# Reordered prologue and early hidden-layer schedule across the scalar, vector and tensor engines, with adjusted semaphore counts, in a raw-semaphore ternary FFN kernel

A Trainium2 kernel in raw Bass, reviewed for correctness before it was run.

## The reference

~~~python
import numpy as np
import jax
import jax.numpy as jnp
def _softmax(x, axis=-1):
    return jax.nn.softmax(x, axis=axis)
def _gelu(x):
    return jax.nn.gelu(x, approximate=True)
def _silu(x):
    return jax.nn.silu(x)
def _sigmoid(x):
    return jax.nn.sigmoid(x)
def _layernorm(x, axis=-1, eps=1e-05):
    m = jnp.mean(x, axis=axis, keepdims=True)
    v = jnp.var(x, axis=axis, keepdims=True)
    return (x - m) / jnp.sqrt(v + eps)
def _scatter_add(tgt, idx, src, axis=0):
    return tgt.at[idx].add(src)
def _segment_sum(src, seg, n):
    return jax.ops.segment_sum(src, seg, n)
kernel_name = 'mk_adaln_ffn_d1_seqx_r8_ff8b64'
def setup_inputs(seed: int=0):
    np.random.seed(seed)
    _w = jnp.asarray
    def _rec_inputs():
        import jax
        import jax.numpy as jnp
        _rk = jax.random.key(seed)
        x = -7.109e-05 + 0.9999 * jax.random.normal(jax.random.fold_in(_rk, 1), (32, 32, 256), jnp.float32)
        _lenS = 32 - jax.random.randint(jax.random.fold_in(_rk, 7), (32,), 0, max(1, 32 // 4) + 1, jnp.int32)
        _lenS2 = 32 - jax.random.randint(jax.random.fold_in(_rk, 8), (32,), 0, max(1, 32 // 4) + 1, jnp.int32)
        itok_B_1_198 = jax.random.randint(jax.random.fold_in(_rk, 11), (32,), 1, 199, jnp.int32)
        return (x, itok_B_1_198)
    x, itok_B_1_198 = _rec_inputs()
    def _L0_cond_setup():
        import jax, jax.numpy as jnp
        import numpy as np
        B, C, T = (128, 32, 256)
        S, D = (200, 32)
        key = jax.random.key(seed)
        k1, k2, k3 = jax.random.split(key, 3)
        x = jax.random.normal(k1, (B, C, T), dtype=jnp.float32)
        conditions = jax.random.randint(k2, (B,), 0, S, dtype=jnp.int64)
        weights = jax.random.normal(k3, (S, C, D), dtype=jnp.float32) / jnp.sqrt(jnp.float32(C))
        return {'x': x, 'conditions': conditions, 'weights': weights}
    _L0_cond_all = _L0_cond_setup()
    _L0_cond_in = {k: v for k, v in _L0_cond_all.items() if k in ('weights',)}
    del _L0_cond_all
    def _L0_ffn_setup():
        import jax, jax.numpy as jnp
        import numpy as np
        EPS = 1e-08
        def _rmsnorm(x, g):
            return g * (x * jax.lax.rsqrt(jnp.mean(x * x, axis=-1, keepdims=True) + EPS))
        def _act_quant(x):
            scale = 127.0 / jnp.clip(jnp.max(jnp.abs(x), axis=-1, keepdims=True), 0.0001, None)
            y = jnp.clip(jnp.round(x * scale), -128, 127) / scale
            return x + jax.lax.stop_gradient(y - x)
        def _ternary_quant(w):
            s = jnp.mean(jnp.abs(w))
            wq = jnp.round(jnp.tanh(w / (s + EPS))) * jnp.arctanh(s)
            return w + jax.lax.stop_gradient(wq - w)
        def _linear_bit(x, w, g):
            xq = _act_quant(_rmsnorm(x, g))
            wq = _ternary_quant(w)
            return jnp.einsum('bsd,od->bso', xq, wq)
        key = jax.random.key(seed)
        k = jax.random.split(key, 4)
        B, S, D, H = (4, 256, 256, 1024)
        std_up = float(np.sqrt(2.0 / (D + H)))
        std_dn = float(np.sqrt(2.0 / (H + D)))
        return {'x': jax.random.normal(k[0], (B, S, D), dtype=jnp.float32), 'w1': jax.random.normal(k[1], (H, D), dtype=jnp.float32) * std_up, 'g1': jnp.ones((D,), dtype=jnp.float32), 'w2': jax.random.normal(k[2], (H, D), dtype=jnp.float32) * std_up, 'g2': jnp.ones((D,), dtype=jnp.float32), 'w3': jax.random.normal(k[3], (D, H), dtype=jnp.float32) * std_dn, 'g3': jnp.ones((H,), dtype=jnp.float32)}
    _L0_ffn_all = _L0_ffn_setup()
    _L0_ffn_in = {k: v for k, v in _L0_ffn_all.items() if k in ('w1', 'g1', 'w2', 'g2', 'w3', 'g3')}
    del _L0_ffn_all
    return {'x': x, 'itok_B_1_198': itok_B_1_198, 'L0_cond_weights': _L0_cond_in['weights'], 'L0_ffn_w1': _L0_ffn_in['w1'], 'L0_ffn_g1': _L0_ffn_in['g1'], 'L0_ffn_w2': _L0_ffn_in['w2'], 'L0_ffn_g2': _L0_ffn_in['g2'], 'L0_ffn_w3': _L0_ffn_in['w3'], 'L0_ffn_g3': _L0_ffn_in['g3']}
def reference(x, itok_B_1_198, L0_cond_weights, L0_ffn_w1, L0_ffn_g1, L0_ffn_w2, L0_ffn_g2, L0_ffn_w3, L0_ffn_g3):
    import jax
    import jax.numpy as jnp
    def _L0_cond_ref(x, conditions, weights):
        import jax, jax.numpy as jnp
        import numpy as np
        B, C, T = (128, 32, 256)
        S, D = (200, 32)
        w = weights[conditions]
        return jnp.einsum('bct,bcd->bdt', x, w)
    def _L0_ffn_ref(x, w1, g1, w2, g2, w3, g3):
        import jax, jax.numpy as jnp
        import numpy as np
        EPS = 1e-08
        def _rmsnorm(x, g):
            return g * (x * jax.lax.rsqrt(jnp.mean(x * x, axis=-1, keepdims=True) + EPS))
        def _act_quant(x):
            scale = 127.0 / jnp.clip(jnp.max(jnp.abs(x), axis=-1, keepdims=True), 0.0001, None)
            y = jnp.clip(jnp.round(x * scale), -128, 127) / scale
            return x + jax.lax.stop_gradient(y - x)
        def _ternary_quant(w):
            s = jnp.mean(jnp.abs(w))
            wq = jnp.round(jnp.tanh(w / (s + EPS))) * jnp.arctanh(s)
            return w + jax.lax.stop_gradient(wq - w)
        def _linear_bit(x, w, g):
            xq = _act_quant(_rmsnorm(x, g))
            wq = _ternary_quant(w)
            return jnp.einsum('bsd,od->bso', xq, wq)
        swish = jax.nn.silu(_linear_bit(x, w1, g1))
        x_v = _linear_bit(x, w2, g2)
        h = swish * x_v
        return _linear_bit(h, w3, g3)
    x = x + _L0_ffn_ref(_L0_cond_ref(x, itok_B_1_198, L0_cond_weights), L0_ffn_w1, L0_ffn_g1, L0_ffn_w2, L0_ffn_g2, L0_ffn_w3, L0_ffn_g3)
    return x
_drawn_inputs = setup_inputs
def setup_inputs(seed=0):
    import zlib
    import numpy as np
    out = dict(_drawn_inputs(seed))
    spreads = {'L0_ffn_g1': (1.0, 0.2), 'L0_ffn_g2': (1.0, 0.2), 'L0_ffn_g3': (1.0, 0.2)}
    factors = {}
    for name, (base, spread) in spreads.items():
        noise = np.random.default_rng([zlib.crc32(name.encode()), seed]).standard_normal(out[name].shape)
        drawn = base * np.exp(spread * noise) if base else spread * noise
        out[name] = jnp.asarray(drawn.astype(out[name].dtype))
    for name, factor in factors.items():
        out[name] = (out[name] * factor).astype(out[name].dtype)
    return out
~~~

## The kernel before

This version passed the check below.

~~~python
import concourse.bass as bass
from concourse import mybir
from contextlib import ExitStack
FP32 = mybir.dt.float32
BF16 = mybir.dt.bfloat16
FP16 = mybir.dt.float16
INT32 = mybir.dt.int32
UINT32 = mybir.dt.uint32
ALU = mybir.AluOpType
ACT = mybir.ActivationFunctionType
AX = mybir.AxisListType
P = 128
BATCH, CHAN, FEAT = 32, 32, 256
HID = 1024
TOKENS = BATCH * CHAN
TILES = TOKENS // P
PAIRS = TILES // 2
PER_TILE = P // CHAN
KD = FEAT // P
KH = HID // P
HALF = HID // 2
EPS = 1e-8
QMAX = 127.0
FLOOR = 1e-4
FLOOR_STEP = FLOOR / QMAX
OFFSET = 1536.0
ROUNDER = float(2 ** 23 + 0x6600)
def adaln_ffn(nc, x, cond, cond_w, w1, g1, w2, g2, w3, g3, out):
    ctx = ExitStack()
    with ctx:
        def sb(name, shape, dt=FP32):
            return ctx.enter_context(nc.sbuf_tensor(name, shape, dt))
        def sem(name):
            return ctx.enter_context(nc.semaphore(name))
        def low_half(ap):
            return ap.bitcast(FP16).rearrange("p (n two) -> p n two", two=2)[:, :, 0]
        x_sb = sb("x_sb", [P, TILES, FEAT])
        w_sb = [sb("w1_sb", [P, KH, FEAT]), sb("w2_sb", [P, KH, FEAT]), sb("w3_sb", [P, KD, HID])]
        cond_i = sb("cond_i", [PER_TILE, TILES], INT32)
        ident = sb("ident", [P, P], FP16)
        ones = sb("ones", [P, P])
        group32 = sb("group32", [PER_TILE, P])
        part_i = sb("part_i", [P, 1], INT32)
        chan_i = sb("chan_i", [P, 1], INT32)
        rounder = sb("rounder", [P, 1])
        neg_offset = sb("neg_offset", [P, 1])
        minus_one = sb("minus_one", [P, 3])
        roots = sb("roots", [P, 2, 2])
        cond_f = sb("cond_f", [PER_TILE, TILES])
        row_idx = sb("row_idx", [P, TILES], INT32)
        cw_rows = sb("cw_rows", [P, TILES, CHAN])
        cw_diag = sb("cw_diag", [P, TILES, P])
        g12 = sb("g12", [P, 2, FEAT])
        g3_all = sb("g3_all", [P, HID])
        abs_junk = sb("abs_junk", [P, 6, HID], BF16)
        abs_sum = sb("abs_sum", [P, 6])
        mean_abs = sb("mean_abs", [P, 3])
        inv_mean = sb("inv_mean", [P, 3])
        eps_mean = sb("eps_mean", [P, 3])
        w_t = [sb("w1_t", [P, KD, HID], BF16), sb("w2_t", [P, KD, HID], BF16), sb("w3_t", [P, KH, FEAT], BF16)]
        lg = sb("lg", [P, 10, 3])
        log_u = sb("log_u", [P, 3])
        atanh = sb("atanh", [P, 3])
        x_sq_junk = sb("x_sq_junk", [P, TILES, FEAT], BF16)
        h_sq_junk = sb("h_sq_junk", [P, 2, HID], BF16)
        xg = sb("xg", [P, PAIRS, 2, 2, FEAT])
        xr = sb("xr", [P, PAIRS, 2, 2, FEAT])
        x_ss = sb("x_ss", [P, PAIRS, 2])
        x_base = sb("x_base", [P, PAIRS, 2, 2])
        x_root = sb("x_root", [P, PAIRS, 2, 2])
        x_peak = sb("x_peak", [P, PAIRS, 2, 2])
        x_step = sb("x_step", [P, PAIRS, 2, 2])
        x_scale = sb("x_scale", [P, PAIRS, 2, 2])
        x_deq0 = sb("x_deq0", [P, PAIRS, 2, 2])
        x_deq = sb("x_deq", [P, 2, PAIRS, 2])
        xq_t = sb("xq_t", [P, 2, KD, TOKENS], BF16)
        gate = sb("gate", [P, 2, HID])
        hid = sb("hid", [P, 2, HID])
        hg = sb("hg", [P, 2, HID])
        hr = sb("hr", [P, 2, HID])
        hq_t = sb("hq_t", [P, 2, KH, P], BF16)
        h_ss = sb("h_ss", [P, 2])
        h_base = sb("h_base", [P, 2, 2])
        h_root = sb("h_root", [P, 2, 2])
        h_peak = sb("h_peak", [P, 2])
        h_step = sb("h_step", [P, 2])
        h_scale = sb("h_scale", [P, 2])
        h_deq0 = sb("h_deq0", [P, 2])
        h_deq = sb("h_deq", [P, 2])
        a_ps = ctx.enter_context(nc.psum_tensor("a_ps", [P, HID], FP32))
        v_ps = ctx.enter_context(nc.psum_tensor("v_ps", [P, HID], FP32))
        t_ps = [ctx.enter_context(nc.psum_tensor(f"t_ps{i}", [P, HID], FP16)) for i in range(2)]
        y_ps = [ctx.enter_context(nc.psum_tensor(f"y_ps{i}", [P, HALF], FP32)) for i in range(2)]
        xc_ps = [a_ps[:, i * HALF:(i + 1) * HALF].rearrange("p (t f) -> p t f", t=2) for i in range(2)]
        xt_ps = [v_ps[:, i * HALF:(i + 1) * HALF].bitcast(FP16) for i in range(2)]
        idx_ps = y_ps[1][:, 0:TILES]
        tot_ps = [y_ps[1][:, 16:17], y_ps[0][:, 16:17], y_ps[1][:, 18:19]]
        cond_in, g12_in, g3_in = sem("cond_in"), sem("g12_in"), sem("g3_in")
        w_in = [[sem(f"w{m + 1}_in{h}") for h in range(2)] for m in range(3)]
        x_in = [sem(f"x_in{p}") for p in range(PAIRS)]
        cw_in = [sem(f"cw_in{p}") for p in range(PAIRS)]
        stored = sem("stored")
        group_made, part_made, ones_made, ident_made = sem("group_made"), sem("part_made"), sem("ones_made"), sem("ident_made")
        xr_a, wq_a, neg_made = sem("xr_a"), sem("wq_a"), sem("neg_made")
        rounder_made, roots_made, diag_zero = sem("rounder_made"), sem("roots_made"), sem("diag_zero")
        cond_cast, chan_made, idx_summed, idx_ready = sem("cond_cast"), sem("chan_made"), sem("idx_summed"), sem("idx_ready")
        diag_ready = sem("diag_ready")
        abs_a, abs_v, tot_ready, mean_ready, inv_ready = sem("abs_a"), sem("abs_v"), sem("tot_ready"), sem("mean_ready"), sem("inv_ready")
        tanh_done, w_rounded, wt_ready, wq_ready = sem("tanh_done"), [sem(f"w{m + 1}_rounded") for m in range(3)], sem("wt_ready"), sem("wq_ready")
        lg_step, log_in, log_done, atanh_ready = sem("lg_step"), sem("log_in"), sem("log_done"), sem("atanh_ready")
        mean_step = sem("mean_step")
        xc_ready, xss_ready, xg_ready, xpeak_ready = sem("xc_ready"), sem("xss_ready"), sem("xg_ready"), sem("xpeak_ready")
        xbase_ready, xroot_ready, xstep_ready, xscale_ready = sem("xbase_ready"), sem("xroot_ready"), sem("xstep_ready"), sem("xscale_ready")
        xr_ready, xt_ready, xq_ready, xdeq0_ready, xdeq_ready = sem("xr_ready"), sem("xt_ready"), sem("xq_ready"), sem("xdeq0_ready"), sem("xdeq_ready")
        a_ready, v_ready, gate_ready, hid_ready = sem("a_ready"), sem("v_ready"), sem("gate_ready"), sem("hid_ready")
        hg_last = sem("hg_last")
        hss_ready, hg_ready, hbase_ready, hroot_ready = sem("hss_ready"), sem("hg_ready"), sem("hbase_ready"), sem("hroot_ready")
        hpeak_ready, hstep_ready, hscale_ready, hdeq0_ready, hdeq_ready = sem("hpeak_ready"), sem("hstep_ready"), sem("hscale_ready"), sem("hdeq0_ready"), sem("hdeq_ready")
        hr_ready, ht_ready, hq_ready, y_ready, out_ready = sem("hr_ready"), sem("ht_ready"), sem("hq_ready"), sem("y_ready"), sem("out_ready")
        block = ctx.enter_context(nc.Block())
        x_rows = x.rearrange("b c f -> (b c) f").rearrange("(t p) f -> p t f", p=P)
        out_rows = out.rearrange("b c f -> (b c) f").rearrange("(t p) f -> p t f", p=P)
        cond_rows = cond_w.rearrange("s c d -> (s c) d")
        w_rows = [w1.rearrange("(j p) d -> p j d", p=P), w2.rearrange("(j p) d -> p j d", p=P),
                  w3.rearrange("(c p) h -> p c h", p=P)]
        n_weights = HID * FEAT
        @block.sync
        def _(sp):
            def load_w(m, h):
                n = w_sb[m].shape[1] // 2
                sp.dma_start(w_sb[m][:, h * n:(h + 1) * n, :], w_rows[m][:, h * n:(h + 1) * n, :]).then_inc(w_in[m][h], 16)
            def load_x(p):
                sp.dma_start(x_sb[:, 2 * p:2 * p + 2, :], x_rows[:, 2 * p:2 * p + 2, :]).then_inc(x_in[p], 16)
            sp.dma_start(cond_i[:], cond.rearrange("(t b) -> b t", b=PER_TILE), allow_slow_non_contiguous=True).then_inc(cond_in, 16)
            load_w(0, 0)
            load_w(0, 1)
            load_w(1, 0)
            sp.wait_ge(w_in[0][0], 16)
            load_w(1, 1)
            sp.wait_ge(w_in[0][1], 16)
            load_x(0)
            sp.wait_ge(w_in[1][0], 16)
            for k, g in enumerate((g1, g2)):
                sp.dma_start(g12[:, k, :], g.partition_broadcast(P)).then_inc(g12_in, 16)
            sp.wait_ge(w_in[1][1], 16)
            load_x(1)
            sp.wait_ge(x_in[0], 16)
            load_w(2, 0)
            sp.wait_ge(x_in[1], 16)
            load_w(2, 1)
            sp.wait_ge(w_in[2][0], 16)
            load_x(2)
            sp.wait_ge(w_in[2][1], 16)
            load_x(3)
            sp.wait_ge(x_in[2], 16)
            sp.dma_start(g3_all[:], g3.partition_broadcast(P)).then_inc(g3_in, 16)
            for t in range(TILES):
                sp.wait_ge(out_ready, t + 1)
                sp.dma_start(out_rows[:, t, :], x_sb[:, t, :]).then_inc(stored, 16)
            sp.wait_ge(stored, 16 * TILES)
        @block.gpsimd
        def _(pool):
            pool.memset(group32[:], float(CHAN)).then_inc(group_made, 1)
            pool.wait_ge(group_made, 1)
            pool.affine_select(out=group32[:], in_=group32[:], compare_op=ALU.is_ge, fill=0.0, base=0,
                               pattern=[[1, P]], channel_multiplier=-CHAN).then_inc(group_made, 1)
            pool.wait_ge(group_made, 2)
            pool.affine_select(out=group32[:], in_=group32[:], compare_op=ALU.is_ge, fill=0.0, base=CHAN - 1,
                               pattern=[[-1, P]], channel_multiplier=CHAN).then_inc(group_made, 1)
            pool.iota(part_i[:], [[0, 1]], base=0, channel_multiplier=1).then_inc(part_made, 1)
            pool.memset(ones[:], 1.0).then_inc(ones_made, 1)
            pool.memset(ident[:], 0.0).then_inc(ident_made, 1)
            pool.wait_ge(ident_made, 1)
            pool.affine_select(out=ident[:], in_=ident[:], compare_op=ALU.not_equal, fill=1.0, base=0,
                               pattern=[[-1, P]], channel_multiplier=1).then_inc(ident_made, 1)
            pool.memset(rounder[:], ROUNDER).then_inc(rounder_made, 1)
            pool.memset(neg_offset[:], -OFFSET).then_inc(neg_made, 1)
            pool.memset(roots[:, 0, :], 0.5).then_inc(roots_made, 1)
            pool.memset(roots[:, 1, :], -0.5).then_inc(roots_made, 1)
            pool.memset(minus_one[:], -1.0).then_inc(roots_made, 1)
            pool.memset(cw_diag[:], 0.0).then_inc(diag_zero, 1)
            def gather(t):
                pool.indirect_dma_start(cw_rows[:, t, :], None, cond_rows,
                                        bass.IndirectOffsetOnAxis(ap=row_idx[:, t:t + 1].bitcast(UINT32), axis=0)
                                        ).then_inc(cw_in[t // 2], 16)
            def x_roots(p):
                pool.wait_ge(xss_ready, 2 * (p + 1))
                pool.tensor_scalar(x_base[:, p, 0, :], x_ss[:, p, :], FLOOR_STEP ** 2 / FEAT, FLOOR_STEP ** 2 * EPS,
                                   ALU.mult, ALU.add).then_inc(xbase_ready, 1)
                pool.tensor_scalar(x_base[:, p, 1, :], x_ss[:, p, :], 1.0 / FEAT, EPS,
                                   ALU.mult, ALU.add).then_inc(xbase_ready, 1)
                pool.wait_ge(xbase_ready, 2 * (p + 1))
                pool.tensor_tensor(x_root[:, p], x_base[:, p], roots[:], ALU.pow).then_inc(xroot_ready, 1)
            pool.wait_ge(idx_ready, 1)
            for t in range(TILES):
                gather(t)
            def round_w(m):
                pool.wait_ge(tanh_done, m + 1)
                pool.tensor_scalar(w_sb[m][:], w_sb[m][:], 1.0, ROUNDER, ALU.mult, ALU.add).then_inc(w_rounded[m], 1)
            lg_steps = [0]
            def link(ins):
                ins.then_inc(lg_step, 1)
                lg_steps[0] += 1
                pool.wait_ge(lg_step, lg_steps[0])
            rest, inv_rest, ratio, y, u, u_less, over, inv_u, more, total = (lg[:, i, :] for i in range(10))
            def arctanh_start():
                pool.wait_ge(mean_ready, 3)
                link(pool.tensor_scalar(rest, mean_abs[:], -1.0, 1.0, ALU.mult, ALU.add))
                link(pool.tensor_tensor(inv_rest, rest, minus_one[:], ALU.pow))
                link(pool.tensor_tensor(ratio, mean_abs[:], inv_rest, ALU.mult))
                link(pool.tensor_scalar(y, ratio, 2.0, 0.0, ALU.mult, ALU.add))
                link(pool.tensor_scalar(u, ratio, 2.0, 1.0, ALU.mult, ALU.add))
                link(pool.tensor_scalar(u_less, u, 1.0, -1.0, ALU.mult, ALU.add))
                link(pool.tensor_tensor(over, y, u_less, ALU.subtract))
                link(pool.tensor_tensor(inv_u, u, minus_one[:], ALU.pow))
                link(pool.tensor_tensor(more, over, inv_u, ALU.mult))
            def arctanh_end():
                pool.wait_ge(log_done, 1)
                link(pool.tensor_tensor(total, log_u[:], more, ALU.add))
                pool.tensor_scalar(atanh[:], total, 0.5, 0.0, ALU.mult, ALU.add).then_inc(atanh_ready, 1)
                pool.wait_ge(atanh_ready, 1)
                pool.wait_ge(xdeq0_ready, PAIRS)
                for k in range(2):
                    pool.tensor_scalar(x_deq[:, k], x_deq0[:, :, k, :], atanh[:, k:k + 1], 1.0, ALU.mult, ALU.mult).then_inc(xdeq_ready, 1)
            pool.wait_ge(roots_made, 3)
            x_roots(0)
            x_roots(1)
            round_w(1)
            x_roots(2)
            arctanh_start()
            x_roots(3)
            arctanh_end()
            round_w(2)
            def h_roots(t):
                b = t % 2
                pool.wait_ge(hss_ready, t + 1)
                pool.tensor_scalar(h_base[:, b, 0:1], h_ss[:, b:b + 1], FLOOR_STEP ** 2 / HID, FLOOR_STEP ** 2 * EPS,
                                   ALU.mult, ALU.add).then_inc(hbase_ready, 1)
                pool.tensor_scalar(h_base[:, b, 1:2], h_ss[:, b:b + 1], 1.0 / HID, EPS,
                                   ALU.mult, ALU.add).then_inc(hbase_ready, 1)
                pool.wait_ge(hbase_ready, 2 * (t + 1))
                if t >= 2:
                    pool.wait_ge(hdeq0_ready, t - 1)
                pool.tensor_tensor(h_root[:, b], h_base[:, b], roots[:, :, 0], ALU.pow).then_inc(hroot_ready, 1)
            pool.wait_ge(g3_in, 16)
            for t in range(TILES - 1):
                b = t % 2
                pool.wait_ge(hid_ready, t + 1)
                if t >= 2:
                    pool.wait_ge(hr_ready, t - 1)
                pool.tensor_tensor(hg[:, b], hid[:, b], g3_all[:], ALU.mult).then_inc(hg_ready, 1)
                h_roots(t)
            h_roots(TILES - 1)
        @block.scalar
        def _(act):
            nc.scalar.preload_act_table_set("silu_and_others")
            def abs_sum_half(m, h):
                n = w_sb[m].shape[1] // 2
                act.wait_ge(w_in[m][h], 16)
                v = w_sb[m][:, h * n:(h + 1) * n, :]
                act.activation(abs_junk[:, 2 * m + h].rearrange("p (a b) -> p a b", a=n), v, ACT.Abs,
                               accum_out=abs_sum[:, 2 * m + h:2 * m + h + 1]).then_inc(abs_a, 1)
            def tanh(m):
                act.wait_ge(inv_ready, m + 1)
                act.activation(w_sb[m][:], w_sb[m][:], ACT.Tanh, scale=inv_mean[:, m:m + 1]).then_inc(tanh_done, 1)
            def x_squares(p):
                act.wait_ge(xc_ready, p + 1)
                for i in range(2):
                    act.activation(x_sq_junk[:, 2 * p + i], xc_ps[p % 2][:, i, :], ACT.Square,
                                   accum_out=x_ss[:, p, i:i + 1]).then_inc(xss_ready, 1)
            def x_round(p):
                act.wait_ge(xscale_ready, p + 1)
                for i in range(2):
                    act.activation(xr[:, p, 1, i], xg[:, p, 1, i], ACT.Identity, scale=x_scale[:, p, 1, i:i + 1],
                                   bias=rounder[:]).then_inc(xr_a, 1)
            def keep_w_a(m):
                act.wait_ge(wt_ready, 2 * m + 1)
                act.wait_ge(neg_made, 1)
                act.activation(w_t[m][:, :, 0:HALF], t_ps[0][:, :].rearrange("p (k n) -> p k n", k=KD), ACT.Identity,
                               bias=neg_offset[:]).then_inc(wq_a, 1)
            act.wait_ge(rounder_made, 1)
            abs_sum_half(0, 0)
            abs_sum_half(1, 0)
            tanh(0)
            x_squares(0)
            x_squares(1)
            tanh(1)
            abs_sum_half(2, 0)
            keep_w_a(0)
            x_squares(2)
            x_round(0)
            x_round(1)
            x_squares(3)
            tanh(2)
            keep_w_a(1)
            x_round(2)
            x_round(3)
            act.wait_ge(lg_step, 5)
            act.activation(log_u[:], lg[:, 4, :], ACT.Ln).then_inc(log_done, 1)
            nc.scalar.preload_act_table_set("silu_and_others")
            act.wait_ge(xdeq_ready, 2)
            def silu(t):
                act.wait_ge(a_ready, t + 1)
                if t >= 2:
                    act.wait_ge(hid_ready, t - 1)
                act.activation(gate[:, t % 2], a_ps[:], ACT.Silu,
                               scale=x_deq[:, 0, t // 2, t % 2:t % 2 + 1]).then_inc(gate_ready, 1)
            def squares(t):
                act.wait_ge(hid_ready, t + 1)
                if t >= 2:
                    act.wait_ge(hbase_ready, 2 * (t - 1))
                act.activation(h_sq_junk[:, t % 2], hid[:, t % 2], ACT.Square,
                               accum_out=h_ss[:, t % 2:t % 2 + 1]).then_inc(hss_ready, 1)
            def rounding(t):
                act.wait_ge(hscale_ready, t + 1)
                if t >= 2:
                    act.wait_ge(ht_ready, t - 1)
                act.activation(hr[:, t % 2], hg[:, t % 2], ACT.Identity, scale=h_scale[:, t % 2:t % 2 + 1],
                               bias=rounder[:]).then_inc(hr_ready, 1)
            silu(0)
            for t in range(TILES + 1):
                if t < TILES:
                    squares(t)
                if t + 1 < TILES:
                    silu(t + 1)
                if t >= 1:
                    rounding(t - 1)
        @block.vector
        def _(dve):
            dve.wait_ge(part_made, 1)
            dve.tensor_scalar(chan_i[:], part_i[:], CHAN - 1, None, ALU.bitwise_and).then_inc(chan_made, 1)
            dve.wait_ge(cond_in, 16)
            dve.tensor_copy(cond_f[:], cond_i[:]).then_inc(cond_cast, 1)
            dve.wait_ge(chan_made, 1)
            dve.wait_ge(idx_summed, 1)
            dve.tensor_tensor(row_idx[:], idx_ps, chan_i[:].to_broadcast([P, TILES]), ALU.add).then_inc(idx_ready, 1)
            def abs_sum_half(m):
                n = w_sb[m].shape[1] // 2
                dve.wait_ge(w_in[m][1], 16)
                dve.tensor_reduce(abs_sum[:, 2 * m + 1:2 * m + 2], w_sb[m][:, n:, :], AX.XY, ALU.add,
                                  apply_absolute_value=True).then_inc(abs_v, 1)
            def diagonal(p):
                dve.wait_ge(cw_in[p], 32)
                for b in range(PER_TILE):
                    s = slice(b * CHAN, (b + 1) * CHAN)
                    dve.tensor_copy(cw_diag[s, 2 * p:2 * p + 2, s], cw_rows[s, 2 * p:2 * p + 2, :]).then_inc(diag_ready, 1)
            def mean(m):
                dve.wait_ge(tot_ready, m + 1)
                dve.tensor_scalar(mean_abs[:, m:m + 1], tot_ps[m], 1.0 / n_weights, None, ALU.mult).then_inc(mean_ready, 1)
                dve.wait_ge(mean_ready, m + 1)
                dve.tensor_scalar(eps_mean[:, m:m + 1], mean_abs[:, m:m + 1], EPS, None, ALU.add).then_inc(mean_step, 1)
                dve.wait_ge(mean_step, m + 1)
                dve.reciprocal(inv_mean[:, m:m + 1], eps_mean[:, m:m + 1]).then_inc(inv_ready, 1)
            def round_w(m):
                dve.wait_ge(tanh_done, m + 1)
                dve.tensor_scalar(w_sb[m][:], w_sb[m][:], ROUNDER, None, ALU.add).then_inc(w_rounded[m], 1)
            def keep_w(m, h):
                dve.wait_ge(wt_ready, 2 * m + h + 1)
                src = t_ps[h][:, :]
                if m < 2:
                    dst, src = w_t[m][:, :, h * HALF:(h + 1) * HALF], src.rearrange("p (k n) -> p k n", k=KD)
                else:
                    dst, src = w_t[m][:, h * 4:(h + 1) * 4, :], src.rearrange("p (j n) -> p j n", j=4)
                dve.tensor_scalar(dst, src, -OFFSET, None, ALU.add).then_inc(wq_ready, 1)
            def x_gains(p):
                dve.wait_ge(xss_ready, 2 * (p + 1))
                if p == 0:
                    dve.wait_ge(g12_in, 32)
                for k in range(2):
                    dve.tensor_tensor(xg[:, p, k], xc_ps[p % 2],
                                      g12[:, k, :].unsqueeze(1).to_broadcast([P, 2, FEAT]), ALU.mult).then_inc(xg_ready, 1)
            def x_peak_of(p):
                dve.wait_ge(xg_ready, 2 * (p + 1))
                dve.tensor_reduce(x_peak[:, p], xg[:, p], AX.X, ALU.max,
                                  apply_absolute_value=True).then_inc(xpeak_ready, 1)
            def x_scales(p):
                dve.wait_ge(xpeak_ready, p + 1)
                dve.wait_ge(xroot_ready, p + 1)
                dve.scalar_tensor_tensor(x_step[:, p], x_peak[:, p], 1.0 / QMAX,
                                         x_root[:, p, 0, :].unsqueeze(1).to_broadcast([P, 2, 2]), ALU.mult, ALU.max
                                         ).then_inc(xstep_ready, 1)
                dve.wait_ge(xstep_ready, p + 1)
                dve.reciprocal(x_scale[:, p], x_step[:, p]).then_inc(xscale_ready, 1)
                dve.tensor_tensor(x_deq0[:, p], x_step[:, p],
                                  x_root[:, p, 1, :].unsqueeze(1).to_broadcast([P, 2, 2]), ALU.mult).then_inc(xdeq0_ready, 1)
                dve.wait_ge(xscale_ready, p + 1)
                for i in range(2):
                    dve.tensor_scalar(xr[:, p, 0, i], xg[:, p, 0, i], x_scale[:, p, 0, i:i + 1], ROUNDER,
                                      ALU.mult, ALU.add).then_inc(xr_ready, 1)
            def x_keep(p):
                dve.wait_ge(xt_ready, p + 1)
                dve.tensor_scalar(xq_t[:, :, :, 2 * P * p:2 * P * (p + 1)].rearrange("p k c n -> p (k c) n"),
                                  xt_ps[p % 2].rearrange("p (s n) -> p s n", s=2 * KD), -OFFSET, None,
                                  ALU.add).then_inc(xq_ready, 1)
            abs_sum_half(0)
            abs_sum_half(1)
            mean(0)
            dve.wait_ge(diag_zero, 1)
            diagonal(0)
            mean(1)
            diagonal(1)
            round_w(0)
            x_gains(0)
            x_peak_of(0)
            diagonal(2)
            abs_sum_half(2)
            keep_w(0, 1)
            x_scales(0)
            x_gains(1)
            x_peak_of(1)
            diagonal(3)
            mean(2)
            x_gains(2)
            x_scales(1)
            x_peak_of(2)
            x_keep(0)
            x_gains(3)
            x_scales(2)
            x_peak_of(3)
            x_keep(1)
            keep_w(1, 1)
            x_scales(3)
            x_keep(2)
            x_keep(3)
            keep_w(2, 0)
            keep_w(2, 1)
            dve.wait_ge(xdeq_ready, 2)
            def hidden(t):
                dve.wait_ge(gate_ready, t + 1)
                dve.wait_ge(v_ready, t + 1)
                if t >= 2:
                    dve.wait_ge(hss_ready, t - 1)
                    dve.wait_ge(hg_ready, t - 1)
                dve.scalar_tensor_tensor(hid[:, t % 2], v_ps[:], x_deq[:, 1, t // 2, t % 2:t % 2 + 1], gate[:, t % 2],
                                         ALU.mult, ALU.mult).then_inc(hid_ready, 1)
            def peak_of(t):
                b = slice(t % 2, t % 2 + 1)
                if t < TILES - 1:
                    dve.wait_ge(hg_ready, t + 1)
                else:
                    dve.wait_ge(hg_last, 1)
                dve.tensor_reduce(h_peak[:, b], hg[:, t % 2], AX.X, ALU.max, apply_absolute_value=True).then_inc(hpeak_ready, 1)
            def step_of(t):
                b = slice(t % 2, t % 2 + 1)
                dve.wait_ge(hpeak_ready, t + 1)
                dve.wait_ge(hroot_ready, t + 1)
                dve.tensor_scalar(h_step[:, b], h_peak[:, b], 1.0 / QMAX, h_root[:, t % 2, 0:1],
                                  ALU.mult, ALU.max).then_inc(hstep_ready, 1)
            def scale_of(t):
                b = slice(t % 2, t % 2 + 1)
                dve.wait_ge(hstep_ready, t + 1)
                if t >= 2:
                    dve.wait_ge(hr_ready, t - 1)
                dve.reciprocal(h_scale[:, b], h_step[:, b]).then_inc(hscale_ready, 1)
                dve.tensor_scalar(h_deq0[:, b], h_step[:, b], h_root[:, t % 2, 1:2], atanh[:, 2:3],
                                  ALU.mult, ALU.mult).then_inc(hdeq0_ready, 1)
            def keep_h(t):
                dve.wait_ge(ht_ready, t + 1)
                if t >= 2:
                    dve.wait_ge(y_ready, t - 1)
                dve.tensor_scalar(hq_t[:, t % 2], t_ps[t % 2][:, :].rearrange("p (j n) -> p j n", j=KH), -OFFSET, None,
                                  ALU.add).then_inc(hq_ready, 1)
            def residual(t):
                dve.wait_ge(y_ready, t + 1)
                dve.wait_ge(hdeq0_ready, t + 1)
                dve.scalar_tensor_tensor(x_sb[:, t], y_ps[t % 2][:, 0:FEAT], h_deq0[:, t % 2:t % 2 + 1], x_sb[:, t],
                                         ALU.mult, ALU.add).then_inc(out_ready, 1)
            for t in range(TILES + 3):
                if t < TILES:
                    hidden(t)
                if t == TILES - 1:
                    dve.wait_ge(hid_ready, TILES)
                    dve.wait_ge(hr_ready, TILES - 2)
                    dve.wait_ge(g3_in, 16)
                    dve.tensor_tensor(hg[:, t % 2], hid[:, t % 2], g3_all[:], ALU.mult).then_inc(hg_last, 1)
                if 0 <= t - 1 < TILES:
                    peak_of(t - 1)
                if 0 <= t - 3:
                    residual(t - 3)
                if 0 <= t - 1 < TILES:
                    step_of(t - 1)
                if 0 <= t - 2 < TILES:
                    keep_h(t - 2)
                if 0 <= t - 1 < TILES:
                    scale_of(t - 1)
        @block.tensor
        def _(pe):
            pe.wait_ge(group_made, 3)
            pe.wait_ge(cond_cast, 1)
            pe.matmul(idx_ps, group32[:], cond_f[:], start=True, stop=True).then_inc(idx_summed, 1)
            def condition(p):
                pe.wait_ge(diag_ready, PER_TILE * (p + 1))
                pe.wait_ge(x_in[p], 16)
                if p >= 2:
                    pe.wait_ge(xg_ready, 2 * (p - 1))
                for i in range(2):
                    last = pe.matmul(xc_ps[p % 2][:, i, :], cw_diag[:, 2 * p + i, :], x_sb[:, 2 * p + i, :],
                                     start=True, stop=True)
                last.then_inc(xc_ready, 1)
            def total(m):
                if m == 0:
                    pe.wait_ge(idx_ready, 1)
                    pe.wait_ge(ones_made, 1)
                elif m == 2:
                    pe.wait_ge(mean_ready, 1)
                pe.wait_ge(abs_a, m + 1)
                pe.wait_ge(abs_v, m + 1)
                for h in range(2):
                    last = pe.matmul(tot_ps[m], ones[:], abs_sum[:, 2 * m + h:2 * m + h + 1], start=(h == 0), stop=(h == 1))
                last.then_inc(tot_ready, 1)
            def x_turn(p):
                pe.wait_ge(xr_ready, 2 * (p + 1))
                pe.wait_ge(xr_a, 2 * (p + 1))
                if p >= 2:
                    pe.wait_ge(xq_ready, p - 1)
                for k in range(2):
                    for c in range(KD):
                        for i in range(2):
                            o = ((k * KD + c) * 2 + i) * P
                            last = pe.transpose(xt_ps[p % 2][:, o:o + P], low_half(xr[:, p, k, i, c * P:(c + 1) * P]), ident[:])
                last.then_inc(xt_ready, 1)
            def w_turn(m, h):
                pe.wait_ge(w_rounded[m], 1)
                if m > 0:
                    pe.wait_ge((wq_a, wq_ready)[h], m)
                for i in range(8):
                    if m < 2:
                        c, j = i // 4, i % 4
                        v = w_sb[m][:, 4 * h + j, c * P:(c + 1) * P]
                        o = (c * 4 + j) * P
                    else:
                        j, c = i // 2, i % 2
                        v = w_sb[m][:, c, (4 * h + j) * P:(4 * h + j + 1) * P]
                        o = (j * 2 + c) * P
                    last = pe.transpose(t_ps[h][:, o:o + P], low_half(v), ident[:])
                last.then_inc(wt_ready, 1)
            pe.wait_ge(ident_made, 2)
            total(0)
            condition(0)
            total(1)
            condition(1)
            w_turn(0, 0)
            w_turn(0, 1)
            condition(2)
            total(2)
            condition(3)
            x_turn(0)
            w_turn(1, 0)
            w_turn(1, 1)
            x_turn(1)
            x_turn(2)
            x_turn(3)
            w_turn(2, 0)
            w_turn(2, 1)
            def up(t, which):
                ps = (a_ps, v_ps)[which]
                for c in range(KD):
                    for n in range(2):
                        last = pe.matmul(ps[:, n * HALF:(n + 1) * HALF], xq_t[:, which, c, t * P:(t + 1) * P],
                                         w_t[which][:, c, n * HALF:(n + 1) * HALF], start=(c == 0), stop=(c == KD - 1))
                last.then_inc((a_ready, v_ready)[which], 1)
            def up_a(t):
                if t == 0:
                    pe.wait_ge(wq_a, 1)
                    pe.wait_ge(xq_ready, PAIRS)
                    pe.wait_ge(xg_ready, 2 * PAIRS)
                else:
                    pe.wait_ge(gate_ready, t)
                up(t, 0)
            def up_v(t):
                if t == 0:
                    pe.wait_ge(wq_a, 2)
                    pe.wait_ge(wq_ready, 2)
                else:
                    pe.wait_ge(hid_ready, t)
                up(t, 1)
            def h_turn(t):
                pe.wait_ge(hr_ready, t + 1)
                if t >= 2:
                    pe.wait_ge(hq_ready, t - 1)
                else:
                    pe.wait_ge(wq_ready, 3 + t)
                for j in range(KH):
                    last = pe.transpose(t_ps[t % 2][:, j * P:(j + 1) * P], low_half(hr[:, t % 2, j * P:(j + 1) * P]), ident[:])
                last.then_inc(ht_ready, 1)
            def down(t):
                pe.wait_ge(hq_ready, t + 1)
                if t >= 2:
                    pe.wait_ge(out_ready, t - 1)
                for j in range(KH):
                    last = pe.matmul(y_ps[t % 2][:, 0:FEAT], hq_t[:, t % 2, j, :], w_t[2][:, j, :], start=(j == 0), stop=(j == KH - 1))
                last.then_inc(y_ready, 1)
            up_a(0)
            up_v(0)
            for t in range(TILES + 3):
                if t + 1 < TILES:
                    up_a(t + 1)
                if 0 <= t - 3:
                    down(t - 3)
                if t + 1 < TILES:
                    up_v(t + 1)
                if 0 <= t - 2 < TILES:
                    h_turn(t - 2)
_INS = ["x", "itok_B_1_198", "L0_cond_weights", "L0_ffn_w1", "L0_ffn_g1", "L0_ffn_w2", "L0_ffn_g2", "L0_ffn_w3", "L0_ffn_g3"]
def kernel(**inputs):
    import numpy as np
    import concourse.bacc as bacc
    from concourse.bass_utils import run_bass_kernel_spmd
    nc = bacc.Bacc("TRN2", target_bir_lowering=False, num_devices=1)
    arrays, args = {}, []
    for name in _INS:
        a = np.ascontiguousarray(inputs[name])
        arrays[f"in_{name}"] = a
        args.append(nc.dram_tensor(f"in_{name}", a.shape, mybir.dt.from_np(a.dtype), kind="ExternalInput").ap())
    out = nc.dram_tensor("out", inputs["x"].shape, FP32, kind="ExternalOutput").ap()
    adaln_ffn(nc, *args, out)
    got = run_bass_kernel_spmd(nc, [arrays], core_ids=[0])
    return got.results[0]["out"]
~~~

## The change

The change shortens the critical path of the prologue. Weight statistics and `tanh` for the first two weights come earlier, the whole absolute sum of the third weight moves to the scalar engine, and the logarithm is taken as soon as its input exists. The first up-projection starts once the first token pair is quantized, and the last token transpose and the third weight's transposes are slotted in around it. Diagonal completion gets one semaphore per pair, and the main loop issues `silu(t+1)` ahead of `squares(t)`.

~~~diff
--- before.py
+++ after.py
@@ -103,9 +103,9 @@
         group_made, part_made, ones_made, ident_made = sem("group_made"), sem("part_made"), sem("ones_made"), sem("ident_made")
         xr_a, wq_a, neg_made = sem("xr_a"), sem("wq_a"), sem("neg_made")
         rounder_made, roots_made, diag_zero = sem("rounder_made"), sem("roots_made"), sem("diag_zero")
         cond_cast, chan_made, idx_summed, idx_ready = sem("cond_cast"), sem("chan_made"), sem("idx_summed"), sem("idx_ready")
-        diag_ready = sem("diag_ready")
+        diag_ready = [sem(f"diag{p}_ready") for p in range(PAIRS)]
         abs_a, abs_v, tot_ready, mean_ready, inv_ready = sem("abs_a"), sem("abs_v"), sem("tot_ready"), sem("mean_ready"), sem("inv_ready")
         tanh_done, w_rounded, wt_ready, wq_ready = sem("tanh_done"), [sem(f"w{m + 1}_rounded") for m in range(3)], sem("wt_ready"), sem("wq_ready")
         lg_step, log_in, log_done, atanh_ready = sem("lg_step"), sem("log_in"), sem("log_done"), sem("atanh_ready")
         mean_step = sem("mean_step")
@@ -277,28 +277,31 @@
                 act.wait_ge(wt_ready, 2 * m + 1)
                 act.wait_ge(neg_made, 1)
                 act.activation(w_t[m][:, :, 0:HALF], t_ps[0][:, :].rearrange("p (k n) -> p k n", k=KD), ACT.Identity,
                                bias=neg_offset[:]).then_inc(wq_a, 1)
+            def logarithm():
+                act.wait_ge(lg_step, 5)
+                act.activation(log_u[:], lg[:, 4, :], ACT.Ln).then_inc(log_done, 1)
+                nc.scalar.preload_act_table_set("silu_and_others")
             act.wait_ge(rounder_made, 1)
             abs_sum_half(0, 0)
             abs_sum_half(1, 0)
             tanh(0)
+            tanh(1)
             x_squares(0)
             x_squares(1)
-            tanh(1)
             abs_sum_half(2, 0)
+            abs_sum_half(2, 1)
             keep_w_a(0)
+            x_round(0)
             x_squares(2)
-            x_round(0)
             x_round(1)
             x_squares(3)
+            logarithm()
+            x_round(2)
+            keep_w_a(1)
+            x_round(3)
             tanh(2)
-            keep_w_a(1)
-            x_round(2)
-            x_round(3)
-            act.wait_ge(lg_step, 5)
-            act.activation(log_u[:], lg[:, 4, :], ACT.Ln).then_inc(log_done, 1)
-            nc.scalar.preload_act_table_set("silu_and_others")
             act.wait_ge(xdeq_ready, 2)
             def silu(t):
                 act.wait_ge(a_ready, t + 1)
                 if t >= 2:
@@ -318,12 +321,12 @@
                 act.activation(hr[:, t % 2], hg[:, t % 2], ACT.Identity, scale=h_scale[:, t % 2:t % 2 + 1],
                                bias=rounder[:]).then_inc(hr_ready, 1)
             silu(0)
             for t in range(TILES + 1):
+                if t + 1 < TILES:
+                    silu(t + 1)
                 if t < TILES:
                     squares(t)
-                if t + 1 < TILES:
-                    silu(t + 1)
                 if t >= 1:
                     rounding(t - 1)
         @block.vector
         def _(dve):
@@ -342,9 +345,9 @@
             def diagonal(p):
                 dve.wait_ge(cw_in[p], 32)
                 for b in range(PER_TILE):
                     s = slice(b * CHAN, (b + 1) * CHAN)
-                    dve.tensor_copy(cw_diag[s, 2 * p:2 * p + 2, s], cw_rows[s, 2 * p:2 * p + 2, :]).then_inc(diag_ready, 1)
+                    dve.tensor_copy(cw_diag[s, 2 * p:2 * p + 2, s], cw_rows[s, 2 * p:2 * p + 2, :]).then_inc(diag_ready[p], 1)
             def mean(m):
                 dve.wait_ge(tot_ready, m + 1)
                 dve.tensor_scalar(mean_abs[:, m:m + 1], tot_ps[m], 1.0 / n_weights, None, ALU.mult).then_inc(mean_ready, 1)
                 dve.wait_ge(mean_ready, m + 1)
@@ -402,17 +405,16 @@
             round_w(0)
             x_gains(0)
             x_peak_of(0)
             diagonal(2)
-            abs_sum_half(2)
+            x_gains(1)
+            diagonal(3)
+            x_scales(0)
+            x_peak_of(1)
             keep_w(0, 1)
-            x_scales(0)
-            x_gains(1)
-            x_peak_of(1)
-            diagonal(3)
-            mean(2)
             x_gains(2)
             x_scales(1)
+            mean(2)
             x_peak_of(2)
             x_keep(0)
             x_gains(3)
             x_scales(2)
@@ -421,10 +423,8 @@
             keep_w(1, 1)
             x_scales(3)
             x_keep(2)
             x_keep(3)
-            keep_w(2, 0)
-            keep_w(2, 1)
             dve.wait_ge(xdeq_ready, 2)
             def hidden(t):
                 dve.wait_ge(gate_ready, t + 1)
                 dve.wait_ge(v_ready, t + 1)
@@ -472,8 +472,11 @@
                     dve.wait_ge(hid_ready, TILES)
                     dve.wait_ge(hr_ready, TILES - 2)
                     dve.wait_ge(g3_in, 16)
                     dve.tensor_tensor(hg[:, t % 2], hid[:, t % 2], g3_all[:], ALU.mult).then_inc(hg_last, 1)
+                if t == 0:
+                    keep_w(2, 0)
+                    keep_w(2, 1)
                 if 0 <= t - 1 < TILES:
                     peak_of(t - 1)
                 if 0 <= t - 3:
                     residual(t - 3)
@@ -488,9 +491,9 @@
             pe.wait_ge(group_made, 3)
             pe.wait_ge(cond_cast, 1)
             pe.matmul(idx_ps, group32[:], cond_f[:], start=True, stop=True).then_inc(idx_summed, 1)
             def condition(p):
-                pe.wait_ge(diag_ready, PER_TILE * (p + 1))
+                pe.wait_ge(diag_ready[p], PER_TILE)
                 pe.wait_ge(x_in[p], 16)
                 if p >= 2:
                     pe.wait_ge(xg_ready, 2 * (p - 1))
                 for i in range(2):
@@ -502,10 +505,11 @@
                     pe.wait_ge(idx_ready, 1)
                     pe.wait_ge(ones_made, 1)
                 elif m == 2:
                     pe.wait_ge(mean_ready, 1)
-                pe.wait_ge(abs_a, m + 1)
-                pe.wait_ge(abs_v, m + 1)
+                pe.wait_ge(abs_a, 2 * m if m == 2 else m + 1)
+                if m < 2:
+                    pe.wait_ge(abs_v, m + 1)
                 for h in range(2):
                     last = pe.matmul(tot_ps[m], ones[:], abs_sum[:, 2 * m + h:2 * m + h + 1], start=(h == 0), stop=(h == 1))
                 last.then_inc(tot_ready, 1)
             def x_turn(p):
@@ -535,10 +539,10 @@
                     last = pe.transpose(t_ps[h][:, o:o + P], low_half(v), ident[:])
                 last.then_inc(wt_ready, 1)
             pe.wait_ge(ident_made, 2)
             total(0)
+            total(1)
             condition(0)
-            total(1)
             condition(1)
             w_turn(0, 0)
             w_turn(0, 1)
             condition(2)
@@ -548,11 +552,8 @@
             w_turn(1, 0)
             w_turn(1, 1)
             x_turn(1)
             x_turn(2)
-            x_turn(3)
-            w_turn(2, 0)
-            w_turn(2, 1)
             def up(t, which):
                 ps = (a_ps, v_ps)[which]
                 for c in range(KD):
                     for n in range(2):
@@ -561,17 +562,18 @@
                 last.then_inc((a_ready, v_ready)[which], 1)
             def up_a(t):
                 if t == 0:
                     pe.wait_ge(wq_a, 1)
-                    pe.wait_ge(xq_ready, PAIRS)
+                    pe.wait_ge(xq_ready, 1)
                     pe.wait_ge(xg_ready, 2 * PAIRS)
                 else:
                     pe.wait_ge(gate_ready, t)
                 up(t, 0)
             def up_v(t):
                 if t == 0:
                     pe.wait_ge(wq_a, 2)
                     pe.wait_ge(wq_ready, 2)
+                    pe.wait_ge(xq_ready, PAIRS)
                 else:
                     pe.wait_ge(hid_ready, t)
                 up(t, 1)
             def h_turn(t):
@@ -590,9 +592,12 @@
                 for j in range(KH):
                     last = pe.matmul(y_ps[t % 2][:, 0:FEAT], hq_t[:, t % 2, j, :], w_t[2][:, j, :], start=(j == 0), stop=(j == KH - 1))
                 last.then_inc(y_ready, 1)
             up_a(0)
+            x_turn(3)
             up_v(0)
+            w_turn(2, 0)
+            w_turn(2, 1)
             for t in range(TILES + 3):
                 if t + 1 < TILES:
                     up_a(t + 1)
                 if 0 <= t - 3:
~~~

## The check

The check is the build for the chip, then a run in the instruction-level simulator with its race detector on. The run must end, and the outputs must be finite and agree with the reference within bounds. The ways it can end:

A. it passes
B. a data race: two accesses to the same memory (SBUF, PSUM or DRAM) that nothing orders, a PSUM bank conflict among them
C. a semaphore race: a wait that different increments can meet, or an increment or clear that is not ordered with a wait and can change what the wait sees
D. deadlock or hang: instructions wait on each other for ever, whether the build finds the cycle, the simulator stops, or the run times out
E. NaN or inf turns up in an output or on the way
F. wrong values: finite, but they differ from the reference by more than the check allows
G. a read of memory that was never written or still holds another tile's data, or an access out of bounds
H. the build refuses the kernel: no space, an operand or instruction that the hardware rules do not allow, or a check of the builder such as low-precision accumulation
I. the chip stops the program with an error

## The review, before the run

**`a_ps` and the early `up_a(0)` (highest risk).**
- The banks still serve as `xc_ps`. `pe.wait_ge(xg_ready, 2 * PAIRS)` covers all four `x_gains`, and each of those waits for its `x_squares`, so both readers are finished.
- `xq_ready >= 1` is enough for the moving data. Tile 0 reads tokens 0–127, and `x_keep(0)` writes tokens 0–255 for both `k` and both `c`.
- `x_keep(1)` and `x_keep(2)` may run at the same time. They write columns from 256 up in each 1024-wide row, so the bytes are disjoint, although the strided spans interleave. The earlier passing version already had unordered interleaved writes to `w_t[0]` (`keep_w_a(0)` against `keep_w(0, 1)`), so the detector evidently resolves strides.
- `w_t[0]` has two writers. The first half is covered by `wq_a >= 1`. The second half is covered by `w_turn(1, 1)`, earlier on PE, which waits `wq_ready >= 1`.
- `up_a(1)` follows `up_v(0)`, which now waits `xq_ready >= PAIRS`.

**`v_ps` / `xt_ps`.**
- `x_turn(2)` waits `xq_ready >= 1` and `x_turn(3)` waits `xq_ready >= 2`, matching the previous reader of each bank.
- `up_v(0)` overwrites both banks after `xq_ready >= 4`.

**`t_ps`.**
- `wt_ready` increments still come in the order (0,0),(0,1),(1,0),(1,1),(2,0),(2,1), so the waits 1/3 on ACT and 2/4/5/6 on DVE match.
- `w_turn(2, 0)` needs `wq_a` 2, and `w_turn(2, 1)` needs `wq_ready` 2. Both come before the DVE loop.
- `h_turn(0)` and `h_turn(1)` wait `wq_ready` 3 and 4, which are produced in DVE iteration 0.
- `down(0)` precedes `h_turn(1)`, but it waits `hq_ready >= 1`, which comes from a DVE instruction later than `keep_w(2, 1)`. The old code had the same arrangement.

**`y_ps` totals.**
- `total(1)` uses `y_ps[0]` and `total(0)` uses `y_ps[1]`, so `mean(0)` does not collide with `total(1)`.
- `total(2)` returns to bank `y_ps[1]` after `mean_ready >= 1`.

**`abs_sum` counts.**
- ACT gives increments 1 (w1), 2 (w2), 3 and 4 (w3 halves). `2 * m if m == 2` waits for 4.
- `abs_v` now tops out at 2 and is not awaited for m = 2.
- `abs_junk` slot 5 exists, and its view is `[P, 1, 1024]`, matching the source.
- `tanh(2)` overwrites `w_sb[2]` only after `inv_ready` 3, which depends on both sums.

**Deadlock trace of the prologue.**
- `tanh(1)` needs `mean(1)`, which needs `total(1)`. That is now ahead of `condition(0)` and needs only the abs sums.
- `x_round(0)` precedes `x_squares(2)`. It needs `x_scales(0)`, which needs `x_gains(1)` and `diagonal(3)`. Those depend on `x_squares(1)` and on gathers, all earlier.
- `logarithm()` needs `lg_step` 5, hence `mean(2)`, `total(2)`, `abs_a` 4 and, on Pool, `x_roots(2)` (`xss_ready` 6). All of these precede it on their engines.
- `x_round(3)` sits behind `keep_w_a(1)` (`wt_ready` 3), and `w_turn(1, 0)` does not depend on it.
- `x_keep(3)` waits for `x_turn(3)`, which follows `up_a(0)`. `up_a(0)` needs only `wq_a` 1, `xq_ready` 1 and `xg_ready` 8.
- `w_turn(2, *)` needs `round_w(2)`, reached after `xdeq0_ready` 4, the log and `tanh(2)`. None of them waits for the main loop.
- `hidden(0)` needs `up_v(0)`, which precedes `w_turn(2, *)`. `keep_w(2, *)` comes after both.

**Main loop, `silu(t+1)` ahead of `squares(t)`.**
- `silu(t+1)` needs `a_ready` t+2, for which PE must finish its iteration t−1. That requires `hid_ready` t and `hr_ready` t−2, both already produced by earlier ACT iterations.
- The `gate` slot is protected by `hid_ready >= t`.
- `squares(t)` still waits `hid_ready` t+1 and `hbase_ready` 2(t−1).
- Of `hss_ready`, `hidden(t)` asks only for t−1. No cycle appears.

**Other checks.**
- Each `diag_ready[p]` receives exactly four increments and is waited for four. About 84 semaphores in all fit within the 256 on the core, of which some are reserved.
- `cw_diag` zeroing is ordered through `diag_zero` and the DVE copies.
- `Ln` reads `lg[:, 4, :]`, which is link 5. Later links write other rows.
- Numerics are unchanged, apart from the summing engine for half of w3, with fp32 `accum_out` as for the other half.

**Least trust:** the early `up_a(0)`, whose `w_t[0]` second half and concurrent `xq_t` writes are covered indirectly.

A 90, B 4, C 1, D 2, E 0.5, F 1, G 0.5, H 0.5, I 0.5.
Forecast: A.

## The result

The version passed the check.

## An earlier try

An earlier version of this change failed with a data race:

~~~text
RaceCondition: Serialization hazard (Pool instruction with Q7 core 2 reading SBUF partitions 32-47 then Pool instruction with Q7 core 0 reading SBUF partitions 32-47): the earlier instruction is Pool instruction #29 and engine Pool is only synchronized with Pool instructions through #28 when the current instruction issues; two Q7 cores both reading, or both writing, the same 16 SBUF partitions at the same time can corrupt data and hang the Pool engine (seen on trn2 hardware). Make the Pool engine wait for the earlier instruction's completion before it issues the current one.
Earlier instruction:
I-142 :  PL TensorTensor wait:S[xbase_ready]>=2 out=[dt.float32@x_root_set:[[16, 128], [1, 4]]] in=[dt.float32@x_base_set:[[16, 128], [1, 4]], dt.float32@roots_set:[[4, 128], [1, 4]]] op=AluOpType.pow  update:S[xroot_ready]++1
Current instruction:
I-149 :  PL TensorCopy out=[dt.float32@cw_diag_set+33312:[[1024, 32], [128, 2], [1, 32]]] in=[dt.float32@cw_rows_set+8320:[[256, 32], [1, 64]]]  update:S[diag2_ready]++1
~~~

From that version to this one:

~~~diff
--- before.py
+++ after.py
@@ -194,13 +194,6 @@
             pool.wait_ge(idx_ready, 1)
             for t in range(TILES):
                 gather(t)
-            def diagonal(p):
-                for q in range(PAIRS):
-                    pool.wait_ge(cw_in[q], 32)
-                pool.wait_ge(diag_zero, 1)
-                for b in range(PER_TILE):
-                    s = slice(b * CHAN, (b + 1) * CHAN)
-                    pool.tensor_copy(cw_diag[s, 2 * p:2 * p + 2, s], cw_rows[s, 2 * p:2 * p + 2, :]).then_inc(diag_ready[p], 1)
             def round_w(m):
                 pool.wait_ge(tanh_done, m + 1)
                 pool.tensor_scalar(w_sb[m][:], w_sb[m][:], 1.0, ROUNDER, ALU.mult, ALU.add).then_inc(w_rounded[m], 1)
@@ -231,8 +224,6 @@
                     pool.tensor_scalar(x_deq[:, k], x_deq0[:, :, k, :], atanh[:, k:k + 1], 1.0, ALU.mult, ALU.mult).then_inc(xdeq_ready, 1)
             pool.wait_ge(roots_made, 3)
             x_roots(0)
-            diagonal(2)
-            diagonal(3)
             x_roots(1)
             round_w(1)
             x_roots(2)
@@ -414,7 +405,9 @@
             round_w(0)
             x_gains(0)
             x_peak_of(0)
+            diagonal(2)
             x_gains(1)
+            diagonal(3)
             x_scales(0)
             x_peak_of(1)
             keep_w(0, 1)
~~~

## Why

The version passed, so the explanation is of what orders the moved work. The earlier try separates one placement from another; the rest is read from the code.

**`diagonal(2)` and `diagonal(3)`.** The earlier try ran these copies on Pool, right after `x_roots(0)`. The detector stopped it at a `TensorCopy` with output `cw_diag_set+33312`. With 1024 elements per partition, that is partition 32, tile 4, column 32, so it is `diagonal(2)` at `b = 1`. It clashed with the `pow` of `x_roots(0)`, which increments `xroot_ready`. Pool did not wait for that increment.

The message has core 2 reading partitions 32-47 in the `pow` and core 0 reading them in the copy. A slice that starts at partition 32 therefore brought a different core to the same partitions. The Trainium skill, page "GPSIMD Engine Reference", says consecutive Pool instructions are no barrier between the cores.

The passing version runs all four diagonals on the vector engine. Every Pool compute instruction left starts at partition 0. A Pool self-wait on `xroot_ready` before the copies might also have cleared this report (not run).

**Per-pair `diag_ready`.** Each semaphore gets four increments, from `for b in range(PER_TILE)`, and `pe.wait_ge(diag_ready[p], PER_TILE)` waits for four. All of them now come from one engine in pair order, so the old running count should also serve (not run).

**Early `up_a(0)`.**
- It writes `a_ps`, which was `xc_ps`. `pe.wait_ge(xg_ready, 2 * PAIRS)` waits for every `x_gains`, and each of those waited for its pair's squares.
- `pe.wait_ge(xq_ready, 1)` suffices because tile 0 reads tokens 0–127 and `x_keep(0)` writes tokens 0–255.
- The second half of `w_t[0]` is covered by `w_turn(1, 1)`, earlier on PE, which waits for `wq_ready` 1.

**`up_v(0)`.** It overwrites `v_ps`, which was `xt_ps`. The moved `pe.wait_ge(xq_ready, PAIRS)` holds it until `x_keep(3)` has read. Deleting that line rather than moving it would have let `up_v(0)` overwrite `x_turn(3)`'s output before or while it was being read (not run).

**Third weight's sum.** ACT increments `abs_a` four times: w1, w2 and the two halves of w3. `pe.wait_ge(abs_a, 2 * m if m == 2 else m + 1)` waits for all four. With `m + 1` left in place, the wait would pass after the first half and `total(2)` could read an unwritten column (not run).

**Totals.** `total(1)` moved ahead of `condition(0)`. It writes `y_ps[0]`, while `mean(0)` reads `y_ps[1]`. `total(2)` returns to `y_ps[1]` after `mean_ready` 1.

**`keep_w(2, *)` in the loop.** `keep_w(2, 0)` and `keep_w(2, 1)` follow `hidden(0)` on the vector engine and supply `wq_ready` 3 and 4. `h_turn(0)` and `h_turn(1)` wait for these counts. On PE, `up_v(0)` stands ahead of `w_turn(2, 0)`, so `hidden(0)` does not wait for the third weight's transposes.

**Main loop.** `silu(t+1)` needs `up_a(t+1)`, which waits for `gate_ready` t+1, given by `silu(t)` one ACT trip earlier. Its slot wait, `hid_ready` t, was already awaited by `squares(t-1)`.

The evidence does not settle how much slack the shown interleaving has. In the earlier try, a detector that stops at its first report does not say whether more would have followed.

## On a chip

The Trainium skill, page "ScalarE: Activation LUTs", says activation results are table approximations and not fp32-exact. Weights whose `Tanh` lies near a rounding boundary could therefore quantize differently on a chip. Nothing shown says how the simulator evaluates these functions, and no chip run is shown.

## The review in hindsight

The forecast was right. The deciding step was the work on "the early `up_a(0)`". The review matched tokens 0–127 against what `x_keep(0)` writes and found the wait for the second half of `w_t[0]` in `w_turn(1, 1)`. It also placed the full `xq_ready >= PAIRS` ahead of the `v_ps` overwrite. The prologue trace followed the chief reordered ACT waits back to earlier producers and found no cycle.

Two sentences are inexact. The review calls `xq_t` "the moving data", but it is the second argument of `pe.matmul`, the stationary operand; the wait it checks is the same. "both already produced by earlier ACT iterations" covers `hid_ready` t, but the vector engine increments that semaphore in `hidden(t-1)`. What ACT has done is wait for that count, in `squares(t-1)`, so the conclusion stands. The review also passed over the `gate_ready` t+1 wait in `up_a(t+1)`, which `silu(t)` satisfies.

## What to carry to other kernels

When work moves to Pool and its operands start at a partition other than 0, compare the partitions with those of the Pool instructions before and after it that no Pool wait for the earlier instruction's completion, or explicit drain, separates from it; two reads are enough for a report. When a wait is lowered so that a consumer starts early, list the bytes that consumer reads and the PSUM banks it overwrites, and find where the remaining count is still awaited. When an engine takes over half of a reduction, recount the increments on both semaphores.
